# A change to a kernel

A Trainium2 kernel in raw Bass. Each change is traced through the code before it is run; then its result is given, and at the end why.

## The kernel

This version passes the check below. Parts that the changes do not touch are left out, as marked.

~~~python
from contextlib import ExitStack
import concourse.bass as bass
from concourse import mybir
F32 = mybir.dt.float32
F32R = mybir.dt.float32r
ALU = mybir.AluOpType
ACT = mybir.ActivationFunctionType
P = 128
BANK = 512
EPS = 1e-5
GATE_MIN = 0.25
LOG1P_TERMS = 9
FC2_LAG = 3
HID_RING = 4
SLOT_CHANS = 16
SLOTS = 2
def adaln_block(nc, x, log_tau, log_dt, mix, D, n1w, n1b, n2w, n2b, fc1_w, fc1_b, fc2_w, fc2_b,
                w0, w1, w2, fbias, cond, wmod, out):
    B, T, C = x.shape
    N = mix.shape[1]
    HID = fc1_w.shape[0]
    G = T // P
    KB = C // P
    MB = HID // P
    HALF = P // 2
    TILES = G * B
    NMOD = wmod.shape[1] // C
    MOD_BANKS = NMOD * C // BANK
    SA, CA, GA, SB, CB, GB, GAB2 = range(NMOD + 1)
    BANK_CHANS = BANK // TILES
    CONV_BANKS = C // BANK_CHANS
    assert N == HALF and B * C == 2 * BANK and KB == 2 and G % 4 == 0 and 2 * HALF == P
    top = slice(0, HALF)
    bot = slice(HALF, P)
    with ExitStack() as ctx:
        def tile(stack, name, shape, dt=F32, side="left"):
            return stack.enter_context(nc.sbuf_tensor(name, shape, dt, side=side))
        def sem(name):
            return ctx.enter_context(nc.semaphore(name))
# ... lines 40 to 86 left out
        conv = ExitStack()
        zh = tile(conv, "zh", [P, G, B, C])
        toep = tile(conv, "toep", [P, SLOTS, SLOT_CHANS, HALF])
        early = ExitStack()
        z = tile(early, "z", [P, 2, B, C], side="right")
# ... lines 92 to 123 left out
        ps = ctx.enter_context(nc.psum_tensor("ps", [P, 8, BANK], F32))
        acc, f1, tr, fo = (ps[:, 2 * i:2 * i + 2, :] for i in range(4))
        def by_batch(pair):
            return pair.rearrange("p a n -> p (a n)").rearrange("p (b c) -> p b c", c=C)
        mod_d = nc.dram_tensor("mod_d", (B, NMOD + 1, C), F32, kind="Internal").ap()
        toep_d = nc.dram_tensor("toep_d", (HALF, C, HALF), F32, kind="Internal").ap()
# ... lines 130 to 134 left out
        x_in = [sem("x_in0"), sem("x_in1")]
        toep_in = [sem(f"toep_in{s}") for s in range(SLOTS)]
        fc_in = [sem("fc_in0"), sem("fc_in1")]
        xr_in, stored = [sem("xr_in0"), sem("xr_in1")], sem("stored")
# ... lines 139 to 150 left out
            sem("bn_both"), sem("parts_both"), sem("mv_both"), sem("ve_both"), sem("rstd_both"), sem("nmr_both"))
        bn_done = [sem("bn_x1"), sem("bn_x2")]
        parts_done = [sem("parts_x1"), sem("parts_x2")]
        mv_done = [sem("mv_x1"), sem("mv_x2")]
        ve_done = [sem("ve_x1"), sem("ve_x2")]
        rstd_done = [sem("rstd_x1"), sem("rstd_x2")]
        nmr_done = [sem("nmr_x1"), sem("nmr_x2")]
        z_done, za_done, h_done, zh_done = sem("z_done"), sem("za_done"), sem("h_done"), sem("zh_done")
        z_mm, st_done, carried, y_mul, y_mm, y_added = sem("z_mm"), sem("st_done"), sem("carried"), sem("y_mul"), sem("y_mm"), sem("y_added")
        conv_mm, conv_added, p_added = sem("conv_mm"), sem("conv_added"), sem("p_added")
        wt_tr, wt_hi, wt_lo = sem("wt_tr"), sem("wt_hi"), sem("wt_lo")
        zn_done, zn_tr, gT_done, g_split = sem("zn_done"), sem("zn_tr"), sem("gT_done"), sem("g_split")
        fc1_mm, gelu_done, hid_split, fc2_mm = sem("fc1_mm"), sem("gelu_done"), sem("hid_split"), sem("fc2_mm")
        g_hi_done, hid_hi_done, f_hi_done = sem("g_hi_done"), sem("hid_hi_done"), sem("f_hi_done")
        s1_done, s2_done, xg_done, x2_done = sem("s1_done"), sem("s2_done"), sem("xg_done"), sem("x2_done")
        zf_done, zf_tr, fT_done, f_split, f_mm = sem("zf_done"), sem("zf_tr"), sem("fT_done"), sem("f_split"), sem("f_mm")
        fb_done, tanh_done, gated, out_done = sem("fb_done"), sem("tanh_done"), sem("gated"), sem("out_done")
        def live(k):
            return not isinstance(k, int) or 0 <= k < G
        def after(k):
            return not isinstance(k, int) or k >= 0
        def sweep(eng, step, first, last, full_from, full_to):
            for t in range(first, full_from):
                step(t, t % 2)
            with eng.Fori(full_from // 2, (full_to + 1) // 2) as pair:
                for par in range(2):
                    step(pair * 2 + par, par)
            for t in range(full_to + 1, last + 1):
                step(t, t % 2)
        def kinds(t):
            return slice(0 if live(t + 2) else 1, 2 if live(t) else 1)
        FIRST_STEPS = dict(first=-2, last=G + 1, full_from=2, full_to=G - 3)
        FIRST_STEPS_LEFT = dict(FIRST_STEPS, first=2)
        STEPS = dict(first=-1, last=G + 1, full_from=2, full_to=G - 3)
        def group(t, k):
            return t[:, k, :, :] if isinstance(k, int) else t[:, bass.ds(k, 1), :, :].rearrange("p o b c -> p (o b) c")
        def dram_group(t, k):
            return t[k, :, :, :] if isinstance(k, int) else t[bass.ds(k, 1), :, :, :].rearrange("o p b c -> (o p) b c")
        def conv_chans(n):
            return slice(n * BANK_CHANS, (n + 1) * BANK_CHANS)
        def over_batches(t):
            return t.unsqueeze(1).to_broadcast([P, B, C])
        def column(v):
            return v.rearrange("(k p) -> p k", p=P)
        def spread(v, parts):
            return v.unsqueeze(0).to_broadcast([parts, v.shape[0]])
        POOL_TABLES = 14
        N_SP = LOG1P_TERMS + 9
        FC1_BANKS = KB * HID // BANK
        WEIGHT_BANKS = FC1_BANKS + MB * C // BANK
        assert 2 * WEIGHT_BANKS <= CONV_BANKS
        def weight_bank_at(n):
            return n // 2 if n % 2 and n // 2 < WEIGHT_BANKS else None
        block = ctx.enter_context(nc.Block())
        def weight_banks(fc1, fc2):
            banks = [fc1[:, k, q * BANK:(q + 1) * BANK] for k in range(KB) for q in range(HID // BANK)]
            return banks + [fc2[:, 2 * q:2 * q + 2, :].rearrange("p m c -> p (m c)") for q in range(MB // 2)]
        @block.sync
        def _(sp):
            def load_x(k, par):
                if not isinstance(k, int):
                    sp.wait_ge(x_in[par], (k - par) * 8)
                elif k >= 2:
                    sp.wait_ge(x_in[par], k // 2 * 16)
                sp.dma_start(group(h, k), dram_group(x_g, k)).then_inc(x_in[par], 16)
            with nc.allow_non_contiguous_dma(reason="columns of a few hundred words, once"):
                w = wmod.rearrange("(k p) n -> p k n", p=P)
                sp.dma_start(wm[:, :, 0:BANK], w[:, :, 0:BANK]).then_inc(wmod_a_in, 16)
                for dup in range(2):
                    sp.dma_start(mixn[:, :, dup, :], mix.rearrange("(k p) n -> p k n", p=P)).then_inc(mix_in, 16)
                sp.dma_start(wm[:, :, BANK:NMOD * C], w[:, :, BANK:NMOD * C]).then_inc(wmod_in, 16)
                load_x(0, 0)
                load_x(1, 1)
                sp.dma_start(n1w_t[:, :], spread(n1w, P)).then_inc(norm1_in, 16)
                sp.dma_start(n1b_t[:, :], spread(n1b, P)).then_inc(norm1_in, 16)
                sp.dma_start(dcol[:, 0, :], column(D)).then_inc(norm1_in, 16)
                sp.dma_start(dcol[:, 1, :], column(n1w)).then_inc(norm1_in, 16)
                sp.dma_start(drow[HALF:HALF + 1, :], spread(D, 1)).then_inc(norm1_in, 16)
            for i, w in enumerate((w0, w1, w2)):
                sp.dma_start(wn[:, i, :, :], w.rearrange("(k p) n -> p k n", p=P)).then_inc(ffn_in, 16)
            load_x(2, 0)
            load_x(3, 1)
            def columns():
                sp.dma_start(b2r[:, :], spread(fc2_b, B)).then_inc(b2_in, 16)
                sp.dma_start(fb_t[:, :], spread(fbias, P)).then_inc(columns_in, 16)
                with nc.allow_non_contiguous_dma(reason="columns of a few hundred words, once"):
                    sp.dma_start(n2w_c[:, :], column(n2w)).then_inc(columns_in, 16)
                    sp.dma_start(n2b_c[:, :], column(n2b)).then_inc(columns_in, 16)
                    sp.dma_start(fc1b_c[:, :], column(fc1_b)).then_inc(columns_in, 16)
            def rows(q, t, s):
                src = bass.AP(tensor=mod_d.tensor, offset=q * C, ap=[[0, P], [(NMOD + 1) * C, B], [1, C]])
                sp.dma_start(t[:, :, :], src).then_inc(s, 16)
            sp.wait_ge(mod_a_rows, 1)
# ... lines 244 to 260 left out
            def store_toep(k):
                row = kpad[:, k, :]
                src = bass.AP(tensor=row.tensor, offset=row.offset + HALF - 1, ap=[row.ap[0], [-1, HALF], [1, HALF]])
                sp.dma_start(toep_d[:, k * P:(k + 1) * P, :].rearrange("s c t -> c s t"), src).then_inc(k_out, 16)
# ... lines 265 to 273 left out
            def load_toep(slot):
                ring = slot % SLOTS
                for half in range(2):
                    src = toep_d[:, slot * SLOT_CHANS:(slot + 1) * SLOT_CHANS, :]
                    sp.dma_start(toep[half * HALF:(half + 1) * HALF, ring, :, :], src).then_inc(toep_in[ring], 16)
            sp.wait_ge(k_out, 16 * KB)
            sp.wait_ge(wf_split, 1)
            sp.wait_ge(p_done, G // B)
            for slot in range(SLOTS):
                load_toep(slot)
            sp.wait_ge(y_added, G)
            def load_weights(q):
                if q >= 2:
                    sp.wait_ge(wt_tr, q - 1)
                if q < FC1_BANKS:
                    k, m = q // (MB // 4), q % (MB // 4) * 4
                    src = fc1_w.rearrange("(m p) c -> p m c", p=P)[:, m:m + 4, k * P:(k + 1) * P]
                    dst = w_raw[:, q % 2, :].rearrange("p (m c) -> p m c", m=4)
                else:
                    m = (q - FC1_BANKS) * 2
                    src = fc2_w.rearrange("(k p) n -> p k n", p=P)[:, :, m * P:(m + 2) * P]
                    dst = w_raw[:, q % 2, :].rearrange("p (k n) -> p k n", k=KB)
                sp.dma_start(dst, src).then_inc(fc_in[q % 2], 16)
            for q in range(2):
                load_weights(q)
            for n in range(CONV_BANKS):
                slot = (n + 1) * BANK_CHANS // SLOT_CHANS - 1 + SLOTS
                if (n + 1) * BANK_CHANS % SLOT_CHANS == 0 and slot < C // SLOT_CHANS:
                    sp.wait_ge(conv_mm, n + 1)
                    load_toep(slot)
                q = weight_bank_at(n)
                if q is not None and q + 2 < WEIGHT_BANKS:
                    load_weights(q + 2)
            def step(i, par):
                if live(i - 2):
                    sp.wait_ge(out_done, i - 1)
                    sp.dma_start(dram_group(out_g, i - 2), tb[:, :, :]).then_inc(stored, 16)
                if live(i):
                    if isinstance(i, int) and i == 0:
                        sp.wait_ge(conv_added, CONV_BANKS)
                    sp.dma_start(xr[:, par, :, :], dram_group(x_g, i)).then_inc(xr_in[par], 16)
            sweep(sp, step, **STEPS)
            sp.wait_ge(stored, 16 * G)
        @block.gpsimd
        def _(pool):
            steps = [0]
            def alone(ins):
                steps[0] += 1
                ins.then_inc(tables_set, 1)
                pool.wait_ge(tables_set, steps[0])
            def count(t, pattern, base):
                alone(pool.iota(t, pattern=pattern, base=base, channel_multiplier=0, allow_small_or_imprecise_dtypes=True))
            alone(pool.memset(ones[:, :], 1.0))
            pool.affine_select(out=ident[:, :], in_=ones[:, :], compare_op=ALU.is_equal, fill=0.0, base=0,
# ... lines 328 to 331 left out
            count(times[:, 3, 0:G], [[P, G]], 0)
            count(times[top, 1, :], [[-1, P]], P - 1)
            count(times[bot, 1, 0:HALF], [[-1, HALF]], HALF - 1)
            count(times[top, 2, :], [[1, P]], 1)
            count(times[bot, 2, HALF:P], [[1, HALF]], 1)
            alone(pool.memset(decay[bot, 1, HALF:P], 0.0))
            alone(pool.memset(e_y[bot, 0:HALF], 0.0))
            alone(pool.memset(kpad[:, :, :], 0.0))
            alone(pool.memset(f_all[bot, :, :], 1.0))
            alone(pool.memset(st[top, 0, :, :], 0.0))
            alone(pool.memset(gk[:, :, :], 0.0))
            assert steps[0] == POOL_TABLES
            def step(t, par):
                first = isinstance(t, int) and t == -1
                def modulate():
                    if first:
                        pool.wait_ge(a_in, 32)
                    pool.wait_ge(z_done, t + 2)
                    pool.tensor_tensor(z[:, 1 - par, :, :], z[:, 1 - par, :, :], a_t[:, :, :], ALU.mult).then_inc(za_done, 1)
                if live(t + 1) and not first:
                    modulate()
                if live(t + 2) or live(t):
                    pool.wait_ge(ve_both, t + 3)
                    pool.tensor_tensor(rstd[:, par, kinds(t), :], ve[:, kinds(t), :], mhalf[:, kinds(t), :], ALU.pow) \
                        .then_inc(rstd_both, 1)
                if first:
                    modulate()
                if live(t + 1):
                    pool.wait_ge(za_done, t + 2)
                    pool.tensor_tensor(group(h, t + 1), z[:, 1 - par, :, :], sa_t[:, :, :], ALU.add).then_inc(h_done, 1)
            sweep(pool, step, **FIRST_STEPS)
            def rsqrt(which, n, par):
                pool.wait_ge(ve_done[which], n)
                pool.tensor_tensor(rstd[:, par, which, :], ve[:, which, :], mhalf[:, which, :], ALU.pow) \
                    .then_inc(rstd_done[which], 1)
            pool.wait_ge(p_done, G // B)
            for n in range(CONV_BANKS):
                hc = h[:, :, :, conv_chans(n)]
                pool.wait_ge(conv_added, n + 1)
                pool.tensor_tensor(hc, hc, p_tab[:, :, conv_chans(n)].unsqueeze(2).to_broadcast([P, G, B, BANK_CHANS]),
                                   ALU.add).then_inc(p_added, 1)
            pool.wait_ge(gates_in, 48)
            def main(i, par):
# ... lines 375 to 385 left out
                if live(i):
                    if isinstance(i, int):
                        pool.wait_ge(xr_in[par], (i // 2 + 1) * 16)
                    elif par == 0:
                        pool.wait_ge(xr_in[0], i * 8 + 16)
                    else:
                        pool.wait_ge(xr_in[1], i * 8 + 8)
                    pool.tensor_tensor(xr[:, par, :, :], xr[:, par, :, :], gab2_t[:, :, :], ALU.add).then_inc(xg_done, 1)
            sweep(pool, main, **STEPS)
        @block.scalar
        def _(act):
            with nc.allow_non_contiguous_dma(reason="columns of a few hundred words, once"):
                for k in range(KB):
                    act.dma_start(condT[:, k, :], cond[:, k * P:(k + 1) * P].rearrange("b p -> p b")).then_inc(cond_in, 16)
                act.dma_start(logs[top, 0:1], log_tau.unsqueeze(1)).then_inc(logs_in, 16)
                act.dma_start(logs[bot, 0:1], log_tau.unsqueeze(1)).then_inc(logs_in, 16)
                act.dma_start(logs[:, 1:2], bass.AP(tensor=log_dt.tensor, offset=0, ap=[[0, P], [1, 1]])).then_inc(logs_in, 16)
            act.wait_ge(cond_in, 16 * KB)
            act.activation(sil[:, 0, :, :], condT[:, :, :], ACT.Exp, scale=-1.0).then_inc(cond_exp, 1)
            act.wait_ge(sp_step, 1)
            act.activation(spl[:, 1, :], spl[:, 0, :], ACT.Exp, scale=-1.0).then_inc(log_exp, 1)
            act.wait_ge(sp_step, N_SP)
            act.wait_ge(tables_set, POOL_TABLES)
            act.activation(decay[:, 0, :], times[:, 0, :], ACT.Exp, scale=nega[:, 0:1])
            act.activation(decay[top, 1, :], times[top, 1, :], ACT.Exp, scale=nega[top, 0:1])
            act.activation(decay[bot, 1, 0:HALF], times[bot, 1, 0:HALF], ACT.Exp, scale=nega[bot, 0:1])
            act.activation(decay[:, 2, 0:G], times[:, 3, 0:G], ACT.Exp, scale=nega[:, 0:1])
            act.activation(e_y[top, :], times[top, 2, :], ACT.Exp, scale=nega[top, 0:1])
            act.activation(e_y[bot, HALF:P], times[bot, 2, HALF:P], ACT.Exp, scale=nega[bot, 0:1]).then_inc(decay_done, 1)
            def normed(out_of, in_of, which, par, done):
                for b in range(B):
                    last = act.activation(out_of[:, b, :], in_of[:, b, :], ACT.Identity,
                                          bias=nmr[:, par, which, b:b + 1], scale=rstd[:, par, which, b:b + 1])
                last.then_inc(done, 1)
            def z_of(k, par):
                act.wait_ge(nmr_both, k + 1)
                if after(k - 2):
                    act.wait_ge(h_done, k - 1)
                normed(z[:, par, :, :], group(h, k), 0, par, z_done)
            def half_states_of(k, par):
                act.wait_ge(z_mm, k + 1)
                if after(k - 2):
                    act.wait_ge(y_mul, k - 1)
                act.copy(st[bot, par, :, :], by_batch(acc)[bot, :, :]).then_inc(st_done, 1)
            def zh_of(k, par):
                act.wait_ge(nmr_both, k + 3)
                normed(group(zh, k), group(h, k), 1, par, zh_done)
            def step(t, par):
                if live(t + 1):
                    z_of(t + 1, 1 - par)
                if live(t - 1):
                    half_states_of(t - 1, 1 - par)
                if live(t):
                    zh_of(t, par)
            def times_table(r):
                act.wait_ge(p_mm, r + 1)
                act.copy(p_tab[:, r * B:(r + 1) * B, :], by_batch((fo, tr)[r % 2])).then_inc(p_done, 1)
            z_of(0, 0)
            act.wait_ge(ffn_tr, 1)
            act.copy(wT[:, :, :, :].rearrange("p a k c -> p a (k c)"), fo).then_inc(ffn_trd, 1)
            z_of(1, 1)
            act.wait_ge(ffn_mm, 1)
            act.copy(m12[:, :, :].rearrange("p k c -> p (k c)"), f1[:, 0, :]).then_inc(m12_done, 1)
            act.wait_ge(ffn_mm, 2)
            act.copy(wf[:, :, :].rearrange("p k c -> p (k c)"), f1[:, 1, :]).then_inc(wf_done, 1)
            act.wait_ge(mod_mm, 2)
            zh_of(0, 0)
            z_of(2, 0)
            half_states_of(0, 0)
            for r in range(G // B):
                times_table(r)
            zh_of(1, 1)
            assert KB * NMOD * C >= 2 * B * C
            act.wait_ge(k_ready, 1)
            act.wait_ge(mod_out, 16)
            act.wait_ge(wf_split, 1)
            sweep(act, step, **FIRST_STEPS_LEFT)
            act.wait_ge(y_added, G)
            for q, dst in enumerate(weight_banks(fc1_hi, fc2_hi)):
                act.wait_ge(wt_tr, q + 1)
                act.copy(dst, tr[:, q % 2, :]).then_inc(wt_hi, 1)
            act.wait_ge(conv_added, CONV_BANKS)
            def main(i, par):
                def gelu(m):
                    act.wait_ge(fc1_mm, i * MB + m + 1)
                    if m >= 2 or after(i - 1):
                        act.wait_ge(hid_split, i * MB + m - 1)
                    act.activation(gel[:, m % 2, :], f1[:, m % 2, :], ACT.Gelu, bias=fc1b_c[:, m:m + 1]).then_inc(gelu_done, 1)
                def channel_modulated(k):
                    for b in range(B):
                        last = act.activation(fT[:, k, b * P:(b + 1) * P], fo[:, k, b * P:(b + 1) * P], ACT.Identity,
                                              bias=sb_c[:, k, b:b + 1], scale=cb_c[:, k, b:b + 1])
                    last.then_inc(fT_done, 1)
                if live(i):
                    gelu(0)
                if live(i - 2):
                    act.wait_ge(fb_done, i - 1)
                    act.activation(tb[:, :, :], tb[:, :, :], ACT.Tanh).then_inc(tanh_done, 1)
                if live(i):
                    for m in range(1, 4):
                        gelu(m)
                if live(i - 1):
                    act.wait_ge(nmr_done[1], i)
                    normed(zf, xr[:, 1 - par, :, :], 1, 1 - par, zf_done)
                if live(i):
                    gelu(4)
                    gelu(5)
                if live(i + 1):
                    act.wait_ge(nmr_done[0], i + 2)
                    normed(zn, group(h, i + 1), 0, 1 - par, zn_done)
                if live(i):
                    gelu(6)
                if live(i - 1):
                    act.wait_ge(zf_tr, i)
                    if isinstance(i, int) and i == 1:
                        act.wait_ge(mod_columns_in, 16 * 2 * KB)
                    channel_modulated(0)
# ... lines 503 to 506 left out
                if live(i + 1):
                    act.wait_ge(zn_tr, i + 2)
                    if isinstance(i, int) and i == -1:
                        act.wait_ge(columns_in, 64)
                    for k in range(KB):
                        last = act.activation(gT[:, k, :], tr[:, k, :], ACT.Identity,
                                              bias=n2b_c[:, k:k + 1], scale=n2w_c[:, k:k + 1])
                    last.then_inc(gT_done, 1)
            sweep(act, main, **STEPS)
        @block.vector
        def _(v):
            v.wait_ge(cond_exp, 1)
            v.tensor_scalar(sil[:, 0, :, :], sil[:, 0, :, :], 1.0, None, ALU.add).then_inc(sil_step, 1)
            v.wait_ge(sil_step, 1)
            v.reciprocal(sil[:, 1, :, :], sil[:, 0, :, :]).then_inc(sil_step, 1)
# ... lines 522 to 524 left out
            def chain(ins):
                done[0] += 1
                ins.then_inc(sp_step, 1)
                v.wait_ge(sp_step, done[0])
# ... lines 529 to 531 left out
            v.wait_ge(log_exp, 1)
            chain(v.tensor_scalar(den, y, 2.0, None, ALU.add))
            chain(v.reciprocal(s2, den))
            chain(v.tensor_tensor(s, y, s2, ALU.mult))
            chain(v.tensor_tensor(s2, s, s, ALU.mult))
            chain(v.tensor_scalar(q, s2, 1.0 / (2 * LOG1P_TERMS + 1), None, ALU.mult))
            for j in range(LOG1P_TERMS - 1, 0, -1):
                chain(v.scalar_tensor_tensor(q, q, 1.0 / (2 * j + 1), s2, ALU.add, ALU.mult))
            chain(v.scalar_tensor_tensor(q, q, 1.0, s, ALU.add, ALU.mult))
            chain(v.tensor_scalar(pos, logs[:, :], 0.0, None, ALU.max))
            chain(v.scalar_tensor_tensor(q, q, 2.0, pos, ALU.mult, ALU.add))
            chain(v.scalar_tensor_tensor(nega[:, 0:1], q[:, 0:1], -1.0, q[:, 1:2], ALU.mult, ALU.mult))
            steps = [0]
            def mod(ins):
                steps[0] += 1
                ins.then_inc(mod_step, 1)
                v.wait_ge(mod_step, steps[0])
            def mod_bank(i, r):
                return v.tensor_copy(modr[:, 2 * i:2 * i + 2, :].rearrange("b a c -> b (a c)"), r)
            v.wait_ge(mod_mm, 1)
            mod(mod_bank(0, acc[0:B, 0, :]))
            v.tensor_scalar(modr[:, CA, :], modr[:, CA, :], 1.0, None, ALU.add).then_inc(mod_a_rows, 1)
            v.wait_ge(mod_mm, 2)
            mod_bank(1, acc[0:B, 1, :])
            mod_bank(2, f1[0:B, 0, :]).then_inc(mod_copied, 1)
            def gate_rows():
                v.wait_ge(mod_copied, 1)
                v.tensor_scalar(modr[:, CB, :], modr[:, CB, :], 1.0, None, ALU.add)
                gates = modr[:, GA:GB + 1:GB - GA, :]
                sign, size = gtmp[:, 0, :, :], gtmp[:, 1, :, :]
                v.tensor_scalar(sign, gates, 0.0, 2.0, ALU.is_ge, ALU.mult)
                mod(v.scalar_tensor_tensor(size, gates, -1.0, gates, ALU.mult, ALU.max))
                mod(v.tensor_scalar(size, size, GATE_MIN, None, ALU.max))
                mod(v.scalar_tensor_tensor(gates, sign, -1.0, size, ALU.add, ALU.mult))
                v.wait_ge(b2_in, 16)
                v.tensor_tensor(modr[:, GAB2, :], modr[:, GA, :], b2r[:, :], ALU.mult).then_inc(mod_rows, 1)
            def aggregate(which, bn_sem, parts_sem, mv_sem, ve_sem, n):
                _, m0, s0, _, m1, s1_ = (bn[:, which, :, i] for i in range(6))
                both, apart, spread_ = (mv[:, i, which, :] for i in range(3))
                v.wait_ge(bn_sem, n)
                v.tensor_tensor(both, m0, m1, ALU.add)
                v.tensor_tensor(apart, m0, m1, ALU.subtract)
                v.scalar_tensor_tensor(spread_, s0, C * EPS, s1_, ALU.add, ALU.add).then_inc(parts_sem, 1)
                v.wait_ge(parts_sem, n)
                v.scalar_tensor_tensor(apart, apart, 0.25, apart, ALU.mult, ALU.mult).then_inc(mv_sem, 1)
                v.wait_ge(mv_sem, n)
                v.scalar_tensor_tensor(ve[:, which, :], spread_, 1.0 / C, apart, ALU.mult, ALU.add).then_inc(ve_sem, 1)
            def bn_of(src, which):
                for b in range(B):
                    last = v.bn_stats(bn[:, which, b, :], src[:, b, :])
                return last
            def step(t, par):
                if live(t + 2):
                    if isinstance(t, int):
                        v.wait_ge(x_in[par], 16 * ((t + 2) // 2 + 1))
                    elif par == 0:
                        v.wait_ge(x_in[0], t * 8 + 32)
                    else:
                        v.wait_ge(x_in[1], t * 8 + 24)
                    last = bn_of(group(h, t + 2), 0)
                if live(t):
                    v.wait_ge(h_done, t + 1)
                    last = bn_of(group(h, t), 1)
                if live(t + 2) or live(t):
                    last.then_inc(bn_both, 1)
                    aggregate(kinds(t), bn_both, parts_both, mv_both, ve_both, t + 3)
                if live(t - 1):
                    v.wait_ge(z_mm, t)
                    if after(t - 2):
                        v.wait_ge(carried, t - 1)
                        v.wait_ge(y_mul, t - 1)
                    v.scalar_tensor_tensor(st[top, par, :, :], st[top, 1 - par, :, :], d_g[:, 0:1], by_batch(acc)[top, :, :],
                                           ALU.mult, ALU.add).then_inc(carried, 1)
                if live(t + 2) or live(t):
                    v.wait_ge(rstd_both, t + 3)
                    v.scalar_tensor_tensor(nmr[:, par, kinds(t), :], mv[:, 0, kinds(t), :], -0.5, rstd[:, par, kinds(t), :],
                                           ALU.mult, ALU.mult).then_inc(nmr_both, 1)
                if live(t - 1):
                    v.wait_ge(st_done, t)
                    if after(t - 3):
                        v.wait_ge(y_mm, t - 2)
                    v.tensor_tensor(ym[:, 1 - par, :, :], st[:, 1 - par, :, :], over_batches(mixw[:, :]), ALU.mult) \
                        .then_inc(y_mul, 1)
                if live(t - 2):
                    v.wait_ge(y_mm, t - 1)
                    v.tensor_tensor(group(h, t - 2), group(h, t - 2), by_batch(f1), ALU.add).then_inc(y_added, 1)
            step(-2, 0)
            step(-1, 1)
            v.wait_ge(mix_tr, 1)
            v.wait_ge(norm1_in, 80)
            mixps = f1[:, 1, 0:C]
            v.tensor_tensor(mixw[:, :], mixps, n1w_t[:, :], ALU.mult)
            v.tensor_tensor(mixb[top, :], mixps[top, :], n1b_t[top, :], ALU.mult)
            v.tensor_tensor(mixb[HALF:HALF + 1, :], drow[HALF:HALF + 1, :], n1b_t[HALF:HALF + 1, :], ALU.mult).then_inc(mix_step, 1)
            v.wait_ge(wz_tr, 1)
            v.tensor_copy(w_z[:, :], tr[:, 0, 0:P]).then_inc(wz_done, 1)
            v.wait_ge(decay_done, 1)
            v.wait_ge(ident_set, 1)
            v.tensor_copy(d_g[:, :], decay[top, 2, 1:2]).then_inc(dg_done, 1)
            v.tensor_tensor(dcol[:, 0, :], dcol[:, 0, :], dcol[:, 1, :], ALU.mult).then_inc(k_step, 1)
            v.wait_ge(k_mm, 1)
            v.tensor_copy(kpad[:, :, HALF - 1:P - 1], tr[:, 1, 0:P].rearrange("p (k d) -> p k d", k=KB)).then_inc(k_step, 1)
            v.wait_ge(k_step, 2)
            v.tensor_tensor(kpad[:, :, HALF - 1], kpad[:, :, HALF - 1], dcol[:, 0, :], ALU.add).then_inc(k_ready, 1)
            step(0, 0)
            gate_rows()
            v.tensor_tensor_scan(f_first[:, :], ones[top, :], decay[top, 0, :], 0.0, ALU.mult, ALU.add).then_inc(f_step, 1)
            v.wait_ge(f_step, 1)
            v.tensor_scalar(gk[:, 0, 0:G], decay[top, 2, 0:G], f_first[:, P - 1:P], None, ALU.mult).then_inc(f_step, 1)
            v.wait_ge(f_step, 2)
            v.tensor_tensor_scan(gk[:, 1, 1:G + 1], ones[top, 0:G], gk[:, 0, 0:G], 0.0, ALU.mult, ALU.add)
            v.tensor_tensor(f_all[top, :, :], f_first[:, :].unsqueeze(1).to_broadcast([HALF, G, P]),
                            decay[top, 2, 0:G].unsqueeze(2).to_broadcast([HALF, G, P]), ALU.mult).then_inc(f_step, 1)
            v.wait_ge(f_step, 3)
            v.tensor_tensor(f_all[top, :, :], f_all[top, :, :],
                            gk[:, 1, 0:G].unsqueeze(2).to_broadcast([HALF, G, P]), ALU.add).then_inc(f_ready, 1)
            v.wait_ge(wf_done, 1)
            v.tensor_copy(wf_hi[:, :, :], wf[:, :, :]).then_inc(f_step, 1)
            v.wait_ge(f_step, 4)
            v.tensor_tensor(wf_lo[:, :, :], wf[:, :, :], wf_hi[:, :, :].bitcast(F32), ALU.subtract).then_inc(wf_split, 1)
            step(1, 1)
            sweep(v, step, **FIRST_STEPS_LEFT)
            def statistics(src, which, n):
                bn_of(src, which).then_inc(bn_done[which], 1)
                aggregate(which, bn_done[which], parts_done[which], mv_done[which], ve_done[which], n)
            def shift(which, n, par):
                v.wait_ge(rstd_done[which], n)
                v.scalar_tensor_tensor(nmr[:, par, which, :], mv[:, 0, which, :], -0.5, rstd[:, par, which, :],
                                       ALU.mult, ALU.mult).then_inc(nmr_done[which], 1)
            def low_part(lo, whole, hi, done):
                v.tensor_tensor(lo, whole, hi.bitcast(F32), ALU.subtract).then_inc(done, 1)
            lows = weight_banks(fc1_lo, fc2_lo)
            highs = weight_banks(fc1_hi, fc2_hi)
            for n in range(CONV_BANKS):
                v.wait_ge(conv_mm, n + 1)
                hc = h[:, :, :, conv_chans(n)].rearrange("p g b c -> p (g b) c")
                bank = ps[:, n % 4, :].rearrange("p (c t) -> p t c", t=TILES)
                v.tensor_tensor(hc, hc, bank, ALU.add).then_inc(conv_added, 1)
                q = weight_bank_at(n)
                if q is not None:
                    v.wait_ge(wt_hi, q + 1)
                    low_part(lows[q], tr[:, q % 2, :], highs[q], wt_lo)
            def main(i, par):
                def split_hidden(m):
                    ring = m % HID_RING
                    v.wait_ge(gelu_done, i * MB + m + 1)
                    if m >= HID_RING or after(i - 1):
                        v.wait_ge(fc2_mm, i * MB + m + 1 - HID_RING)
                    v.tensor_copy(hid_hi[:, ring, :], gel[:, m % 2, :]).then_inc(hid_hi_done, 1)
                    v.wait_ge(hid_hi_done, i * MB + m + 1)
                    low_part(hid_lo[:, ring, :], gel[:, m % 2, :], hid_hi[:, ring, :], hid_split)
                if live(i - 1):
                    v.wait_ge(fc2_mm, i * MB)
                    if after(i - 2):
                        v.wait_ge(x2_done, i - 1)
                    v.tensor_tensor(s1[:, :, :], by_batch(acc), group(h, i - 1), ALU.add).then_inc(s1_done, 1)
                    v.wait_ge(s1_done, i)
                    v.tensor_tensor(s1[:, :, :], s1[:, :, :], ga_t[:, :, :], ALU.mult).then_inc(s2_done, 1)
                if live(i - 2):
                    v.wait_ge(f_mm, i - 1)
                    if after(i - 3):
                        v.wait_ge(stored, 16 * (i - 2))
                    v.tensor_tensor(tb[:, :, :], by_batch(fo), over_batches(fb_t[:, :]), ALU.add).then_inc(fb_done, 1)
                if live(i):
                    split_hidden(0)
                if live(i - 1):
                    v.wait_ge(x2_done, i)
                    statistics(xr[:, 1 - par, :, :], 1, i)
                if live(i):
                    split_hidden(1)
                if live(i - 2):
                    v.wait_ge(gated, i - 1)
                    v.tensor_tensor(tb[:, :, :], tb[:, :, :], xr[:, par, :, :], ALU.add).then_inc(out_done, 1)
                if live(i - 1):
                    shift(1, i, 1 - par)
                if live(i):
                    split_hidden(2)
# ... lines 709 to 722 left out
                if live(i + 1):
# ... lines 724 to 728 left out
                    low_part(g_lo[:, :, :], gT[:, :, :], g_hi[:, :, :], g_split)
            v.wait_ge(p_added, CONV_BANKS)
            v.wait_ge(columns_in, 64)
            sweep(v, main, **STEPS)
        @block.tensor
        def _(pe):
            def mm(o, lhs, rhs, start, stop):
                return pe.matmul(o, lhs, rhs, start=start, stop=stop)
            pe.wait_ge(sil_step, 3)
            for i, bank in enumerate((acc[0:B, 0, :], acc[0:B, 1, :], f1[0:B, 0, :])):
                pe.wait_ge(wmod_in if i else wmod_a_in, 16)
                for k in range(KB):
                    last = mm(bank, sil[:, 0, k, :], wm[:, k, i * BANK:(i + 1) * BANK], k == 0, k == KB - 1)
                if i != 1:
                    last.then_inc(mod_mm, 1)
# ... lines 744 to 758 left out
            for k in range(KB):
                last = mm(tr[:, 1, k * HALF:(k + 1) * HALF], mixw[top, k * P:(k + 1) * P], decay[top, 0, 0:HALF], True, True)
            last.then_inc(k_mm, 1)
            pe.wait_ge(ffn_trd, 1)
            pe.wait_ge(mod_copied, 1)
            pe.wait_ge(mix_step, 1)
            for i, rhs in ((1, wn[:, 2, :, :]), (0, m12[:, :, :])):
                if i == 0:
                    pe.wait_ge(m12_done, 1)
                for r in range(KB):
                    for k in range(KB):
                        last = mm(f1[:, 1 - i, r * C:(r + 1) * C], wT[:, i, k, r * P:(r + 1) * P], rhs[:, k, :], k == 0, k == KB - 1)
                last.then_inc(ffn_mm, 1)
            def times_table(r):
                if r >= 2:
                    pe.wait_ge(p_done, r - 1)
                for b in range(B):
                    last = mm(by_batch((fo, tr)[r % 2])[:, b, :], f_all[0:HALF + 1, r * B + b, :], mixb[0:HALF + 1, :], True, True)
                last.then_inc(p_mm, 1)
            def states_of(k):
                pe.wait_ge(zh_done, k + 1)
                if after(k - 1):
                    pe.wait_ge(st_done, k)
                    pe.wait_ge(carried, k)
                for b in range(B):
                    last = mm(by_batch(acc)[:, b, :], w_z[:, :], group(zh, k)[:, b, :], True, True)
                last.then_inc(z_mm, 1)
            def y_of(k, par):
                pe.wait_ge(y_mul, k + 1)
                if after(k - 1):
                    pe.wait_ge(y_added, k)
                for b in range(B):
                    last = mm(by_batch(f1)[:, b, :], e_y[:, :], ym[:, par, b, :], True, True)
                last.then_inc(y_mm, 1)
            def step(t, par):
                if live(t):
                    states_of(t)
                if live(t - 1):
                    y_of(t - 1, 1 - par)
            pe.wait_ge(wz_done, 1)
            states_of(0)
            pe.wait_ge(f_ready, 1)
            for r in range(G // B):
                times_table(r)
            states_of(1)
            y_of(0, 0)
            sweep(pe, step, **FIRST_STEPS_LEFT)
            def transpose_weights(q):
                pe.wait_ge(fc_in[q % 2], 16 * (q // 2 + 1))
                if q >= 2:
                    pe.wait_ge(wt_lo, q - 1)
                for j in range(4):
                    to = j if q < FC1_BANKS else j % 2 * 2 + j // 2
                    last = pe.transpose(tr[:, q % 2, to * P:(to + 1) * P], w_raw[:, q % 2, j * P:(j + 1) * P], ident[:, :])
                last.then_inc(wt_tr, 1)
            pe.wait_ge(y_added, G)
            for c in range(C):
                ring, place = c // SLOT_CHANS % SLOTS, c % SLOT_CHANS
                n = c // BANK_CHANS
                if place == 0:
                    pe.wait_ge(toep_in[ring], 32 * (c // SLOT_CHANS // SLOTS + 1))
                if c % BANK_CHANS == 0 and n >= 4:
                    pe.wait_ge(conv_added, n - 3)
                col = c % BANK_CHANS * TILES
                for half in (top, bot):
                    last = mm(ps[half, n % 4, col:col + TILES], toep[half, ring, place, :],
                              zh[half, :, :, c].rearrange("p g b -> p (g b)"), True, True)
                if c % BANK_CHANS == BANK_CHANS - 1:
                    last.then_inc(conv_mm, 1)
                    if weight_bank_at(n) is not None:
                        transpose_weights(weight_bank_at(n))
            def transposes(dst, src, ready, n, done):
                pe.wait_ge(ready, n)
                for k in range(KB):
                    for b in range(B):
                        last = pe.transpose(dst[:, k, b * P:(b + 1) * P], src[:, b, k * P:(k + 1) * P], ident[:, :])
                last.then_inc(done, 1)
            def main(i, par):
                def fc1(m):
                    if m == 0:
                        pe.wait_ge(g_split, i + 1)
                    if m >= 2 or after(i - 1):
                        pe.wait_ge(gelu_done, i * MB + m - 1)
                    terms = [(w, g, k) for k in range(KB) for w, g in ((fc1_hi, g_hi), (fc1_hi, g_lo), (fc1_lo, g_hi))]
                    for n, (w, g, k) in enumerate(terms):
                        last = mm(f1[:, m % 2, :], w[:, k, m * P:(m + 1) * P], g[:, k, :], n == 0, n == len(terms) - 1)
                    last.then_inc(fc1_mm, 1)
                def fc2(m):
                    ring = m % HID_RING
                    pe.wait_ge(hid_split, i * MB + m + 1)
                    if m == 0 and after(i - 1):
                        pe.wait_ge(s1_done, i)
                    for b in range(B):
                        for n, (w, g) in enumerate(((fc2_hi, hid_hi), (fc2_lo, hid_hi), (fc2_hi, hid_lo))):
                            last = pe.matmul(by_batch(acc)[:, b, :], g[:, ring, b * P:(b + 1) * P], w[:, m, :],
                                             start=m == 0 and n == 0 and b % 2 == 0, stop=m == MB - 1 and n == 2,
                                             skip_group_check=True)
                    last.then_inc(fc2_mm, 1)
                if live(i):
                    for m in range(6):
                        fc1(m)
                        if m >= FC2_LAG:
                            fc2(m - FC2_LAG)
                if live(i - 1):
                    if after(i - 2):
                        pe.wait_ge(fb_done, i - 1)
                    transposes(fo, zf, zf_done, i, zf_tr)
                if live(i):
                    for m in range(6, MB):
                        fc1(m)
                        fc2(m - FC2_LAG)
# ... lines 870 to 876 left out
                if live(i - 1):
                    pe.wait_ge(f_split, i)
                    for b in range(B):
                        terms = [(g, w, k) for k in range(KB) for g, w in ((f_hi, wf_hi), (f_hi, wf_lo), (f_lo, wf_hi))]
                        for n, (g, w, k) in enumerate(terms):
                            last = mm(by_batch(fo)[:, b, :], g[:, k, b * P:(b + 1) * P], w[:, k, :], n == 0, n == len(terms) - 1)
                    last.then_inc(f_mm, 1)
            pe.wait_ge(conv_added, CONV_BANKS)
            pe.wait_ge(wt_lo, WEIGHT_BANKS)
            sweep(pe, main, **STEPS)
_INS = ["L0_attn_x", "L0_attn_log_tau", "L0_attn_log_dt", "L0_attn_mix", "L0_attn_D", "L0_attn_norm1_w", "L0_attn_norm1_b",
        "L0_attn_norm2_w", "L0_attn_norm2_b", "L0_attn_fc1_w", "L0_attn_fc1_b", "L0_attn_fc2_w", "L0_attn_fc2_b",
        "L0_ffn_weight", "L0_ffn_aux_weight1", "L0_ffn_aux_weight2", "L0_ffn_bias", "L0_c", "L0_wmod"]
def kernel(**inputs):
# ... lines 891 to 896 left out
    for name in _INS:
# ... lines 898 to 901 left out
        args.append(nc.dram_tensor(f"in_{name}_dram", a.shape, _mybir.dt.from_np(a.dtype), kind="ExternalInput").ap())
    shape = inputs["L0_attn_x"].shape
    args.append(nc.dram_tensor("out_0_dram", shape, _mybir.dt.float32, kind="ExternalOutput").ap())
    adaln_block(nc, *args)
    r = _run(nc, [arrays], core_ids=[0])
    return r.results[0]["out_0_dram"]
~~~

## The check

Each version is built for the chip and then run in the instruction-level simulator with its race detector on. The run must end, and the outputs must be finite and agree with the reference within bounds. A version can fail by a data race, a semaphore race, a deadlock, NaN or inf, wrong values, a read of memory that it has not written, or a refusal by the build. The simulator fills memory that was never written with NaN and refuses most reads of bytes that still belong to an earlier tile.

## Change 1, to the kernel above

~~~diff
--- before.py
+++ after.py
@@ -188,6 +188,9 @@
             return t[k, :, :, :] if isinstance(k, int) else t[bass.ds(k, 1), :, :, :].rearrange("o p b c -> (o p) b c")
         def conv_chans(n):
             return slice(n * BANK_CHANS, (n + 1) * BANK_CHANS)
+        CONV_RING = (6, 7, 0, 1, 2, 3)
+        def conv_bank(n):
+            return ps[:, CONV_RING[n % len(CONV_RING)], :]
         def over_batches(t):
             return t.unsqueeze(1).to_broadcast([P, B, C])
         def column(v):
@@ -198,9 +201,9 @@
         N_SP = LOG1P_TERMS + 9
         FC1_BANKS = KB * HID // BANK
         WEIGHT_BANKS = FC1_BANKS + MB * C // BANK
-        assert 2 * WEIGHT_BANKS <= CONV_BANKS
+        assert 2 * WEIGHT_BANKS + 2 <= CONV_BANKS
         def weight_bank_at(n):
-            return n // 2 if n % 2 and n // 2 < WEIGHT_BANKS else None
+            return n // 2 - 1 if n % 2 and 0 < n // 2 <= WEIGHT_BANKS else None
         block = ctx.enter_context(nc.Block())
         def weight_banks(fc1, fc2):
             banks = [fc1[:, k, q * BANK:(q + 1) * BANK] for k in range(KB) for q in range(HID // BANK)]
@@ -431,10 +434,10 @@
                 act.wait_ge(nmr_both, k + 3)
                 normed(group(zh, k), group(h, k), 1, par, zh_done)
             def step(t, par):
-                if live(t + 1):
-                    z_of(t + 1, 1 - par)
                 if live(t - 1):
                     half_states_of(t - 1, 1 - par)
+                if live(t + 2):
+                    z_of(t + 2, par)
                 if live(t):
                     zh_of(t, par)
             def times_table(r):
@@ -449,11 +452,12 @@
             act.wait_ge(ffn_mm, 2)
             act.copy(wf[:, :, :].rearrange("p k c -> p (k c)"), f1[:, 1, :]).then_inc(wf_done, 1)
             act.wait_ge(mod_mm, 2)
+            z_of(2, 0)
             zh_of(0, 0)
-            z_of(2, 0)
             half_states_of(0, 0)
             for r in range(G // B):
                 times_table(r)
+            z_of(3, 1)
             zh_of(1, 1)
             assert KB * NMOD * C >= 2 * B * C
             act.wait_ge(k_ready, 1)
@@ -665,7 +669,7 @@
             for n in range(CONV_BANKS):
                 v.wait_ge(conv_mm, n + 1)
                 hc = h[:, :, :, conv_chans(n)].rearrange("p g b c -> p (g b) c")
-                bank = ps[:, n % 4, :].rearrange("p (c t) -> p t c", t=TILES)
+                bank = conv_bank(n).rearrange("p (c t) -> p t c", t=TILES)
                 v.tensor_tensor(hc, hc, bank, ALU.add).then_inc(conv_added, 1)
                 q = weight_bank_at(n)
                 if q is not None:
@@ -802,7 +806,7 @@
                 times_table(r)
             states_of(1)
             y_of(0, 0)
-            sweep(pe, step, **FIRST_STEPS_LEFT)
+            sweep(pe, step, **dict(FIRST_STEPS_LEFT, last=G - 1))
             def transpose_weights(q):
                 pe.wait_ge(fc_in[q % 2], 16 * (q // 2 + 1))
                 if q >= 2:
@@ -811,22 +815,27 @@
                     to = j if q < FC1_BANKS else j % 2 * 2 + j // 2
                     last = pe.transpose(tr[:, q % 2, to * P:(to + 1) * P], w_raw[:, q % 2, j * P:(j + 1) * P], ident[:, :])
                 last.then_inc(wt_tr, 1)
-            pe.wait_ge(y_added, G)
-            for c in range(C):
-                ring, place = c // SLOT_CHANS % SLOTS, c % SLOT_CHANS
-                n = c // BANK_CHANS
-                if place == 0:
-                    pe.wait_ge(toep_in[ring], 32 * (c // SLOT_CHANS // SLOTS + 1))
-                if c % BANK_CHANS == 0 and n >= 4:
-                    pe.wait_ge(conv_added, n - 3)
-                col = c % BANK_CHANS * TILES
-                for half in (top, bot):
-                    last = mm(ps[half, n % 4, col:col + TILES], toep[half, ring, place, :],
-                              zh[half, :, :, c].rearrange("p g b -> p (g b)"), True, True)
-                if c % BANK_CHANS == BANK_CHANS - 1:
-                    last.then_inc(conv_mm, 1)
-                    if weight_bank_at(n) is not None:
-                        transpose_weights(weight_bank_at(n))
+            def convolve(n):
+                if n >= len(CONV_RING):
+                    pe.wait_ge(conv_added, n + 1 - len(CONV_RING))
+                for c in range(n * BANK_CHANS, (n + 1) * BANK_CHANS):
+                    ring, place = c // SLOT_CHANS % SLOTS, c % SLOT_CHANS
+                    if place == 0:
+                        pe.wait_ge(toep_in[ring], 32 * (c // SLOT_CHANS // SLOTS + 1))
+                    col = c % BANK_CHANS * TILES
+                    for half in (top, bot):
+                        last = mm(conv_bank(n)[half, col:col + TILES], toep[half, ring, place, :],
+                                  zh[half, :, :, c].rearrange("p g b -> p (g b)"), True, True)
+                last.then_inc(conv_mm, 1)
+            convolve(0)
+            convolve(1)
+            y_of(G - 1, (G - 1) % 2)
+            for n in range(2, CONV_BANKS):
+                if n == 4:
+                    pe.wait_ge(y_added, G)
+                convolve(n)
+                if weight_bank_at(n) is not None:
+                    transpose_weights(weight_bank_at(n))
             def transposes(dst, src, ready, n, done):
                 pe.wait_ge(ready, n)
                 for k in range(KB):
~~~

### Trace

1. The hunks, in the diff's order.
- `CONV_RING = (6, 7, 0, 1, 2, 3)` and `conv_bank(n)`: PSUM banks of the convolution, formerly `n % 4`.
- The assert becomes `2 * WEIGHT_BANKS + 2 <= CONV_BANKS`, and `weight_bank_at` moves two banks later (n = 3, 5, ...).
- The ACT `step` puts `half_states_of(t - 1)` first, then `z_of(t + 2, par)`, then `zh_of(t)`. It touches `z`, `nmr`, `rstd`, `st`.
- The ACT prologue puts `z_of(2, 0)` before `zh_of(0, 0)` and adds `z_of(3, 1)` before `zh_of(1, 1)`.
- The DVE convolution add reads `conv_bank(n)`.
- The PE sweep ends at G-1, with `y_of(G - 1, ...)` after `convolve(0)` and `convolve(1)`. The `y_added` wait moves to n == 4, and the `conv_added` wait becomes `n + 1 - 6`.

2. Sizes. `B * C == 2 * BANK` and `KB == 2` give C = 256, B = 4. T is not printed. `zh` and `h` take 4 KiB per group each, so G = 32 would need 256 KiB and cannot fit. G = 16 gives BANK_CHANS = 8 and CONV_BANKS = 32. The test `(n + 1) * BANK_CHANS % SLOT_CHANS == 0` is trivial with 16 channels per bank, and the left and right SBUF stacks suggest pressure; both point to G = 16. HID = 1024 (MB = 8) gives WEIGHT_BANKS = 4 + 4 = 8. Does the new assert hold? 18 <= 32 does. With G = 8 it would read 18 <= 16 and the build would stop; that is a residual risk.

3. Ring and PSUM. `acc` is banks 0-1, `f1` 2-3, `tr` 4-5, `fo` 6-7. `convolve(0)` writes bank 6. Has ACT finished reading `fo` and `tr` in `act.copy(p_tab...)`? PE has no direct wait for the last two copies. PE does wait `toep_in[0]` >= 32, and SP issues those loads only after `sp.wait_ge(p_done, G // B)`. The chain p_done, SP, DMA, toep_in, PE orders it. Nothing in the sweep uses banks 6 and 7.

4. Is `zh` complete at `convolve(0)`? It reads channel c of all groups. The PE sweep with last = G-1 = 15: the loop covers pairs 1 to 6, t = 2..13, then t = 14 and 15. Step 15 runs `states_of(15)`, which waits `zh_done` 16, and `y_of(14, 0)`. Then `y_of(15, 1)` matches the old step 16, `y_of(t - 1, 1 - par)` with par 0. Old step 17 did nothing on PE. So `zh` is complete.

5. `convolve(2)` and `convolve(3)` write banks 0 and 1 before the `y_added` wait. Readers of `acc` for group 15 are `half_states_of(15)` (ACT, bottom) and the `carried` operation (DVE, top). `y_of(15)` waits `y_mul` 16. That multiply waits `st_done` 16, so the ACT read is over. The `carried` operation is an earlier DVE instruction; the Trainium skill page on PSUM calls the VectorE queue strict FIFO. Is FIFO enough as completion order? The increment sits on the multiply. The VectorE page says the next operation does not start until the pipe empties, while warning that this is no data fence for a same-engine read-after-write. Here the issue is a finished PSUM read: its data must have entered the pipe long before, and the old code used the same inference through the later `y_added` increment. The multiply also reads `st[:, 1 - par]` after that operation was issued. The access closes.

6. `convolve(4)` and `convolve(5)` write banks 2 and 3, read by `y_added(15)`. `if n == 4: pe.wait_ge(y_added, G)` covers it. `y_of(15)` itself waits `y_added` 15, so its own write to f1 follows the read of group 14.

7. Ring reuse. At n = 6 the wait is `conv_added` >= 1, the add for n = 0, bank 6. At n = 31 it is >= 26, the add for n = 25; 25 % 6 = 1 and 31 % 6 = 1, bank 7 both. DVE uses the same function. The slice `conv_bank(n)[half, col:col+64]` is 64 columns within 512, and each matmul starts and stops, so clearing bits costs nothing.

8. Weights. n = 3 gives q = 0 and n = 17 gives q = 7. PE at n = 3 transposes into bank 4 before the `y_added` wait: it waits `fc_in[0]` 16, whose load SP issues after `y_added` 16. PE issued `y_of(15)` beforehand, so there is no cycle. SP at n = 1 waits `conv_mm` 2 and loads slot 2, at n = 3 loads slot 3 and then `load_weights(2)` after `wt_tr` 1. `convolve(2)` and `(3)` need slot 1, loaded up front; `convolve(4)` needs slot 2. DVE at n = 3 waits `wt_hi` 1 while PE needs only `conv_added` n - 5. At n = 7, q = 2 waits `wt_lo` 1, which DVE gives at n = 3. No cycle.

9. Could `convolve(0)` block `y_of(15)` for ever? It needs toep slot 0, which waits `k_out`, `wf_split`, `p_done`; none depends on group 15. Lines 265 to 273 of SP are left out.

10. ACT reorder, `z` ring. `z_of(t + 2)` writes `z[:, par]` and waits `h_done` t+1, so Pool's add of group t is over. Middle trip t = 8: z_of(10) waits `nmr_both` 11 and `h_done` 9. DVE step 8 gives 11; it needs `z_mm` 8 (zh_of(7), ACT step 7) and Pool step 8, which waits `z_done` 10 (z_of(9), ACT step 7). All come earlier. `half_states_of(7)` waits `z_mm` 8 and `y_mul` 7, also earlier. No deadlock.

11. `rstd` and `nmr` rings. At Pool step t, `rstd[:, par]` overwrites values read by z_of(t) and zh_of(t-2). The `z_done` t+2 wait implies z_of(t+1), at ACT step t-1, which follows zh_of(t-2). At t = G-1 = 15 no modulate occurs; the last one waited z_done 16, z_of(15), now at ACT step 13 before zh_of(13). Is zh_of(13) done when Pool step 15 writes? Pool waits `ve_both` 18, DVE issued that after `z_mm` 14 in step 14, and PE's states_of(13) waited `zh_done` 14. It is closed by that chain. DVE's `nmr` write at step t comes after `rstd_both` t+3, so the same covers it.

12. Prologue. z_of(2) waits `nmr_both` 3 and `h_done` 1; zh_of(0) already needed 3. z_of(3, 1) waits `nmr_both` 4 and `h_done` 2, while zh_of(1) already needed 4; Pool step 0 gives `h_done` 2. z_of(3) now precedes the waits on `k_ready`, `mod_out`, `wf_split`. Do those guard its output? The assert sizes two groups of `zh`, so they guard `zh` from group 2 on; `z[:, 1]` was already written by z_of(1). The sweep starts with z_of(4) and ends with z_of(15) at t = 13, so each group appears once.

13. Weighing. No fault follows from the printed lines. The riskiest new access is `convolve(2)` into `acc`, closed by `pe.wait_ge(y_mul, k + 1)` in `y_of(G - 1)`; next is the rstd write at step G-1. What remains is the unprinted T in the assert and the left-out SP lines. The forecast is a pass.

Verdict before the run: it passes the check (chance of passing: 88 in 100).

### Result

The version failed with a data race.

~~~text
RaceCondition: Single-core race (core 0)
READ(h) without proper synchronization with prior op WRITE(h) which is DVE instruction #330, but this READ is only synchronized with DVE instructions through #329.
Prior Instruction I-1625 : DVE TensorTensor wait:S[y_mm]>=16 out=[dt.float32@h_set+15360:[[16384, 128], [1, 1024]]] in=[dt.float32@h_set+15360:[[16384, 128], [1, 1024]], dt.float32@ps_set+1024:[[4096, 128], [1, 1024]]] op=AluOpType.add  update:S[y_added]++1
Current Instruction I-1627 : DVE TensorTensor wait:S[conv_mm]>=1 out=[dt.float32@h_set:[[16384, 128], [256, 64], [1, 8]]] in=[dt.float32@h_set:[[16384, 128], [256, 64], [1, 8]], dt.float32@ps_set+3072:[[4096, 128], [1, 64], [64, 8]]] op=AluOpType.add  update:S[conv_added]++1
~~~

## Trying a fix

The READ is the VectorE add for `n = 0`, which waits `conv_mm` >= 1 and reads channels 0 to 7 of all groups of `h`. The prior WRITE, #330, is the `y_added` operation of group 15, at `h` offset 15360. Formerly PE waited `y_added` >= G before its first convolution matmul, so `conv_mm` carried that completion back to VectorE. The change moved that wait to `n == 4`; before `convolve(0)` PE has no wait on the sixteenth increment, and even `y_of(G - 1, ...)` waits only `y_added` >= 15, which matches synchronization through #329. Queue order does not make the write visible. VectorE needs its own wait for all G increments before the first add; `conv_chans(n)` spans every group, so one wait serves every bank. Putting the PE wait back before `convolve(0)` would deadlock, because `y_of(G - 1, ...)` comes later in its stream.

~~~diff
--- before.py
+++ after.py
@@ -667,4 +667,5 @@
             lows = weight_banks(fc1_lo, fc2_lo)
             highs = weight_banks(fc1_hi, fc2_hi)
+            v.wait_ge(y_added, G)
             for n in range(CONV_BANKS):
                 v.wait_ge(conv_mm, n + 1)
~~~

The new wait makes the group 15 write complete before any convolution add reads `h`. It cannot deadlock: VectorE issued all G additions earlier, and the last needs only `y_of(G - 1, ...)`, which PE reaches after two convolution banks that need no `conv_added`. PE reuse of banks 0 to 3 remains ordered by `y_mul` and the wait at `n == 4`. A race hidden behind this one, for instance over memory laid out in left-out lines, is the remaining risk; a pass is likely. Chance of passing: 90 in 100.

The patched version passed the check.

The run confirms that one `v.wait_ge(y_added, G)` before the loop cures the reported race and that the check finds no second fault behind it; the patched version was not run on a chip. The patch gives up only the chance to start the first convolution add before the last `y_added` add has completed. PE keeps its early `convolve(0)` and `convolve(1)`. The same wait inside the loop at `n == 0` would do as well.

## Why change 1 failed

The deciding rule is on the Trainium skill's VectorE page: neither the engine's order nor its DRAIN makes a same-engine read-after-write safe; a semaphore does. Before the change, PE's wait ahead of all convolution matmuls supplied it.

Harm on a chip is unclear and not run. The measured tail staleness concerns the writer's last columns. Here group 15 is read last, and its last words read are 768 to 775 of 1024.

The trace in hindsight. Step 6 is true but too narrow. It tested the moved `if n == 4: pe.wait_ge(y_added, G)` only for banks 2 and 3. Step 7 looked at the DVE add only for its bank, and no step asked what the old wait did for `h`. Step 13 is therefore false where it says that no fault follows from the printed lines: the moved wait and the DVE add are both printed. Step 10 also misreads one count, without effect on its conclusion: `half_states_of(7)` waits `y_mul` 6, not 7, by `act.wait_ge(y_mul, k - 1)`.

Step 5 also supports itself with a point that does not bear on the access. At t = 16 the carried operation writes `st[top, 0]`, while the multiply reads `st[:, 1]`, so that read proves nothing about it. The `acc` access stands unchanged in the patched version, and the checker accepted it; that settles nothing for a chip.

Step 2's inference of G = 16 is confirmed by the printed `h` row of 16384 words.

To carry over. When a wait on one engine is moved past work that signals a second engine, list every buffer whose order the second engine got through that signal, its own earlier writes included. On DVE, a read of what a preceding DVE instruction wrote needs a semaphore path that covers that write, or an explicit drain between the two.
